# A change to a kernel

A Trainium2 kernel in raw Bass. Each change is traced through the code before it is run; then its result is given, and at the end why.

## The inputs

From the reference program:

~~~python
kernel_name = 'mk_vit_tower_postln_d2_tok_img1024_r4_d6d796'
~~~

The reference program's inputs, by name, type and shape:

~~~text
x: float32 [16, 96, 96, 3]
L0_tok_W_proj: float32 [256, 768]
L0_tok_b_proj: float32 [256]
L0_tok_pos_emb: float32 [36, 256]
L0_attn_Wq: float32 [256, 256]
L0_attn_Wk: float32 [64, 256]
L0_attn_Wv: float32 [64, 256]
L0_attn_W1: float32 [1024, 256]
L0_attn_W2: float32 [256, 1024]
L0_ffn_fast_b: float32 [16, 16]
L0_ffn_w_fc: float32 [1024, 256]
L0_ffn_w_proj: float32 [256, 1024]
L0_ffn_u: float32 [1024, 16]
L0_ffn_v: float32 [16, 256]
L0_ffn_gate: float32 []
L1_attn_Wqkv: float32 [256, 768]
L1_attn_Wout: float32 [256, 256]
L1_ffn_ln_w: float32 [256]
L1_ffn_ln_b: float32 [256]
L1_ffn_router_w: float32 [256, 8]
L1_ffn_gate_w: float32 [8, 256, 512]
L1_ffn_up_w: float32 [8, 256, 512]
L1_ffn_down_w: float32 [8, 512, 256]
L1_ffn_sh_gate: float32 [256, 512]
L1_ffn_sh_up: float32 [256, 512]
L1_ffn_sh_down: float32 [512, 256]
~~~

## The kernel

This version passes the check below. Parts that the changes do not touch are left out, as marked.

~~~python
from contextlib import ExitStack
import numpy as np
import concourse.bass as bass
from concourse import mybir
ALU = mybir.AluOpType
ACT = mybir.ActivationFunctionType
F32 = mybir.dt.float32
F32R = mybir.dt.float32r
BF16 = mybir.dt.bfloat16
I32 = mybir.dt.int32
AX = mybir.AxisListType
P = 128
IMAGES = 16
SEQ = 36
TOK = IMAGES * SEQ
HALF = TOK // 2
PAD = 608
D = 256
DC = D // P
PATCH = 768
PC = PATCH // P
HID = 1024
HC = HID // P
HD = 16
KVW = 4 * HD
RANK = 16
TILE = 96
NT = TOK // TILE
# ... lines 29 to 32 left out
EW = 2 * DC * INNER + IC * D
# ... lines 34 to 38 left out
SETS = 4
# ... lines 40 to 42 left out
ROW = D + 1
# ... lines 44 to 51 left out
def program(nc, patches, w_patch, patch_bias, pos, qkv0, w1, w2, w_fc, w_proj, u, v, fast_b, gate, qkv1, w_out,
            ln_w, ln_b, ln_w_row, ln_b_row, router, experts, shared, consts, out):
    ctx = ExitStack()
    with ctx:
        def sb(name, shape, dt=F32):
            return ctx.enter_context(nc.sbuf_tensor(name, shape, dt))
        def sem(name):
            return ctx.enter_context(nc.semaphore(name))
# ... lines 60 to 81 left out
        fcT = sb("fcT", [P, DC, HID], F32R)
        w2_sb = nc.alloc_sbuf_tensor_at("w2_sb", [P, HC, D], F32, offset=next_place())
        projT = sb("projT", [P, HC, D], F32R)
        x_hi = rounded_at("x_hi", ex_base, 3 * EW, [DC, TOK])
        x_lo = rounded_at("x_lo", ex_base, 3 * EW + DC * TOK, [DC, TOK])
        t4 = rounded_at("t4", ex_base, 3 * EW + 2 * DC * TOK, [TOK])
        r_lo = rounded_at("r_lo", ex_base, 6 * EW, [HC, TOK])
        uT = rounded_at("uT", ex_base, 2 * EW + DC * HID, [HID])
        qkv1_sb = sb("qkv1_sb", [P, DC, 3 * D])
        wo_sb = sb("wo_sb", [P, DC, D])
        hT = sb("hT", [P, DC, PAD])
        BIG = HC * TOK
        r_hi = rounded_at("r_hi", next_place(), 0, [HC, TOK])
# ... lines 95 to 98 left out
        late = sb("late", [P, 4096])
        osb = late[:, 1536:2560].rearrange("p (n r d) -> p n r d", n=2, r=2)
        pflat = late[:, 2560:2560 + 32 * SEQ + 32]
        pT = pflat[:, 0:32 * SEQ].rearrange("p (t q i) -> p t q i", t=16, q=2)
        soft = sb("soft", [P, 2, 32, 64])
        oT = sb("oT", [P, DC, TOK])
        xT = sb("xT", [P, DC, TOK])
        tm = sb("tm", [P, NT, D])
        cst = sb("cst", [P, CONSTS])
        small = sb("small", [P, 512])
        _s = [0]
        def sm(n):
            a = _s[0]
            _s[0] += n
            return small[:, a:a + n]
        pbias = sb("pbias", [P, DC])
        pos_sb = sb("pos_sb", [P, DC, SEQ])
        u_sb = sb("u_sb", [P, HC, RANK])
        v_sb = sb("v_sb", [P, DC, RANK])
        fb_sb = sb("fb_sb", [RANK, RANK])
        gate_sb = sb("gate_sb", [P, 1])
        fb4 = under(4, HC * 4 * 32, 4, 32)[0:RANK]
        relus = xT[:, :, :].rearrange("p a b -> p (a b)").rearrange("p (n t) -> p n t", n=4)
        squares = under(4, (HC + 1) * 4 * 32, 4, HALF)
        u4 = under(4, 0, HC, 4 * 32).rearrange("p m (g r) -> p m g r", g=4)
        t1 = oT[0:RANK, 0, :]
        lnw = sb("lnw", [P, DC])
        lnb = sb("lnb", [P, DC])
        router_sb = sb("router_sb", [P, DC, EXPERTS])
        def const(name):
            a, n = CONST[name]
            return cst[:, a:a + n]
        ident, ones = const("ident"), const("ones")
        fc_scale, proj_scale = sm(HC), sm(DC)
        fc_half, fc_nhalf, proj_half, proj_nhalf = sm(HC), sm(HC), sm(DC), sm(DC)
        fc_rs = sm(HC)
        smax, srec = sm(32), sm(32)
        stats_all, mv_all, veps_all, rstd_all = sm(6 * NT), sm(2 * NT), sm(NT), sm(NT)
        stats, mv, veps, rstd = stats_all[:, 0:6 * TH], mv_all[:, 0:2 * TH], veps_all[:, 0:TH], rstd_all[:, 0:TH]
        veps2 = sm(TH)
        mhalf, rstd2 = sm(NT), sm(TH)
        raws = [xT[:, :, :].rearrange("p a b -> p (a b)"), late[:, 0:4 * HALF]]
        swp = tm[:, :, :].rearrange("p a b -> p (a b)")[:, 0:4 * HALF]
        below = late[:, 0:HID]
        xn = late[:, 0:NT * D].rearrange("p (a b) -> p a b", a=NT)
        xe = late[:, NT * D:NT * D + NT * ROW].rearrange("p (a b) -> p a b", a=NT)
        yt = late[:, NT * D:2 * NT * D].rearrange("p (a b) -> p a b", a=NT)
        empty = late[:, NT * D + NT * ROW:NT * D + NT * ROW + ROW]
# ... lines 147 to 165 left out
        ps = ctx.enter_context(nc.psum_tensor("ps", [P, 8, 512], F32))
        def bank(i):
            return ps[:, i, :]
# ... lines 169 to 175 left out
        h_ready = sem("h_ready")
# ... lines 177 to 194 left out
        up_done = sem("up_done")
        up_act = sem("up_act")
        relu_ready = sem("relu_ready")
        hi_ready = sem("hi_ready")
        sq_ready = sem("sq_ready")
        x_hi_ready = sem("x_hi_ready")
        x_lo_ready = sem("x_lo_ready")
        t_hi_ready = sem("t_hi_ready")
        t_lo_ready = sem("t_lo_ready")
        u_zero = sem("u_zero")
        fb_ready = sem("fb_ready")
        fb_zero = sem("fb_zero")
        mid_ready = sem("mid_ready")
        down_done = sem("down_done")
        x_ready = sem("x_ready")
        tm_done = sem("tm_done")
        rstd2_ready = sem("rstd2_ready")
        xn_ready = sem("xn_ready")
        var_ready = sem("var_ready")
        rstd_ready = sem("rstd_ready")
        tm_ready = sem("tm_ready")
        fm_done = sem("fm_done")
        tern_ready = sem("tern_ready")
        consts_set = sem("consts_set")
# ... lines 219 to 226 stand in the diff
        mask_ready = sem("mask_ready")
        sh_act = sem("sh_act")
        route_done = sem("route_done")
        score_t = sem("score_t")
        pos_ready = sem("pos_ready")
        xe_ready = sem("xe_ready")
        zero_ready = sem("zero_ready")
        slots_zero = sem("slots_zero")
        scattered = sem("scattered")
        slot_ld = [sem(f"slot_ld{s}") for s in range(SLOTS)]
        xs_done, xs_out = sem("xs_done"), sem("xs_out")
        gu_done, th_done, mids_ready = sem("gu_done"), sem("th_done"), sem("mids_ready")
        gated = sem("gated")
        hmT_done, hmT_out = sem("hmT_done"), sem("hmT_out")
        y_done, y_out = sem("y_done"), sem("y_out")
        y_st = [sem(f"y_st{i}") for i in range(2)]
        y_back = [sem(f"y_back{h}") for h in range(2)]
        half_set = sem("half_set")
# ... lines 245 to 269 left out
        def cols(H):
            return slice(H * HALF, (H + 1) * HALF)
        block = ctx.enter_context(nc.Block())
        def keys(H):
            return raws[H][:, 2 * HALF:4 * HALF].rearrange("p (c t) -> p c t", c=DC)
# ... lines 275 to 287 left out
        def h_at(stage, H):
            return 4 * stage + 2 * H + 2
        @block.sync
        def _(sp):
            def half_images(H):
                for j in range(3):
                    sp.dma_start(pat_sb[:, 2 * j:2 * j + 2, cols(H)],
                                 patches[2 * j:2 * j + 2, :, cols(H)].rearrange("k p t -> p k t")
# ... lines 296 to 301 left out
            for dst, src in ((u_sb[:], u), (v_sb[:], v), (fb_sb[:], fast_b),
# ... lines 303 to 326 left out
            for H in range(2):
                sp.dma_start(yt[0:TILE, TH * H:TH * H + TH, :],
                             routed[H * HALF:(H + 1) * HALF, :].rearrange("(t p) d -> p t d", p=TILE)
                             ).then_inc(y_back[H], 16)
            for H in range(2):
                sp.wait_ge(fin_ready, H + 1)
                sp.dma_start(out[H * HALF:(H + 1) * HALF, :].rearrange("(t p) d -> p t d", p=TILE),
# ... lines 334 to 336 left out
        def _(pool):
            nc.gpsimd.memset(hT[:, :, TOK:PAD], 0.0).then_inc(pads_zero, 1)
# ... lines 339 to 353 left out
            def rsqrt(n):
                pool.wait_ge(var_ready, n + 1)
                if n:
                    pool.wait_ge(tm_ready, n)
# ... lines 358 to 360 left out
            nc.gpsimd.memset(fb4[:, :, :], 0.0).then_inc(fb_zero, 1)
            pool.wait_ge(fb_zero, 1)
            pool.wait_ge(L["small"], 16 * 7)
            nc.gpsimd.tensor_copy(fb4[:, :, 0:RANK],
                                  fb_sb[:, :].unsqueeze(1).to_broadcast([RANK, 4, RANK])).then_inc(fb_ready, 1)
# ... lines 366 to 368 left out
            for i in range(2 * HC):
                pool.wait_ge(relu_ready, i + 1)
                if i >= 4:
                    pool.wait_ge(mid_ready, 2 * HC + i - 3)
                nc.gpsimd.tensor_tensor(squares[:, i % 4, :], relus[:, i % 4, :], relus[:, i % 4, :],
                                        ALU.mult).then_inc(sq_ready, 1)
            pool.wait_ge(up_done, 4 * HC)
# ... lines 376 to 425 left out
        def _(act):
            def rope_in(layer, H):
                n = 2 * layer + H
                for i in range(4):
                    act.wait_ge(qk_done, 4 * n + i + 1)
                    nc.scalar.activation(raws[H][:, i * HALF:(i + 1) * HALF], ps[:, i, 0:HALF], ACT.Copy,
                                         scale=0.25 if i < 2 else 1.0).then_inc(raw_out, 1)
            def v_in_grouped():
                act.wait_ge(v_ones, 2)
                act.wait_ge(ring_full, ring[("v", 0, 0)] + 1)
                for q in range(2):
                    for hh in range(2):
# ... lines 438 to 440 left out
                        last = nc.scalar.activation(dst[:, :, :, hh, :],
                                                    src.unsqueeze(2).to_broadcast([SEQ, 32, 2, HD]), ACT.Copy)
                last.then_inc(ring_free, 1)
            def v_in(s):
# ... lines 445 to 447 left out
                for q in range(2):
                    for hh in range(2):
# ... lines 450 to 452 left out
                        last = nc.scalar.activation(dst, src[:, :, :, HD * hh:HD * hh + HD], ACT.Copy)
# ... lines 454 to 459 left out
            def weights_in(n):
                for r in range(4):
# ... lines 462 to 464 left out
                    src = bank(ring_bank("p", n, r)).rearrange("p (t q i) -> p t q i", t=4, q=2)[:, :, :, 0:SEQ]
                    nc.scalar.activation(pT[:, 4 * r:4 * r + 4, :, :], src, ACT.Copy).then_inc(ring_free, 1)
            def heads_out(n):
                s = n % SETS
                act.wait_ge(ring_full, ring[("o", n)] + 1)
                nc.scalar.activation(oT[:, :, s * 4 * SEQ:(s + 1) * 4 * SEQ].rearrange("p c (b i) -> p c b i", i=SEQ),
                                     bank(ring_bank("o", n)).rearrange("p (c b i) -> p c b i", c=DC, b=4)[:, :, :, 0:SEQ],
                                     ACT.Copy).then_inc(ring_free, 1)
            def keys_in(layer, H):
                act.wait_ge(k_roped, 2 * layer + H + 1)
                nc.scalar.activation(k2[:, :, 1, cols(H)], keys(H), ACT.Copy,
                                     scale=const("odd")[:, 1:2]).then_inc(k_ready2, 1)
            def first_tanh(i):
                act.wait_ge(up_done, i + 1)
                nc.scalar.activation(mid[:, i % HC, cols(i // HC)], ps[:, i % 4, 0:HALF], ACT.Tanh,
                                     scale=0.5).then_inc(up_act, 1)
            def attention(layer):
                n0 = SETS * layer
                rope_in(layer, 0)
                if layer == 0:
                    keys_in(0, 0)
                    rope_in(0, 1)
                    softmax_exp(n0)
                    v_in_grouped()
                else:
# ... lines 490 to 494 left out
                    softmax_exp(n0)
                    v_in(3)
                weights_in(n0)
                softmax_exp(n0 + 1)
                weights_in(n0 + 1)
                keys_in(layer, 1)
                heads_out(n0)
                softmax_exp(n0 + 2)
                weights_in(n0 + 2)
                heads_out(n0 + 1)
                softmax_exp(n0 + 3)
# ... lines 506 to 508 left out
                weights_in(n0 + 3)
                heads_out(n0 + 2)
# ... lines 511 to 514 left out
            for i in range(4, HC):
                first_tanh(i)
            heads_out(SETS - 1)
            for i in range(HC, 2 * HC):
                first_tanh(i)
            def ternary_out(r):
                act.wait_ge(tern_done, r + 1)
                if r < 4:
                    dst = fcT[:, r // 2, (r % 2) * 512:(r % 2) * 512 + 512]
                else:
                    dst = projT[:, 2 * (r - 4):2 * (r - 4) + 2, :].rearrange("p a b -> p (a b)")
                nc.scalar.activation(dst, bank(r % 4), ACT.Copy).then_inc(tern_out, 1)
            def x_high(H):
                for m in range(2):
                    act.wait_ge(fm_done, 2 * H + m + 1)
                    nc.scalar.activation(x_hi[:, m, cols(H)], ps[:, 4 + 2 * H + m, 0:HALF],
                                         ACT.Copy).then_inc(x_hi_ready, 1)
            for r in range(4):
                ternary_out(r)
# ... lines 534 to 558 stand in the diff
                act.wait_ge(up_done, 4 * HC + 2 * i + 1)
                nc.scalar.activation(shmid[:, i % IC, cols(i // IC)], ps[:, up_bank(i, 0), 0:HALF], ACT.Tanh,
                                     scale=0.5).then_inc(sh_act, 1)
            def experts_rows(pair):
                act.wait_ge(xe_done, pair + 1)
                for t in (2 * pair, 2 * pair + 1):
                    nc.scalar.activation(xe[0:TILE, t, 0:D], ps[0:TILE, xe_bank(t), (t % 2) * D:(t % 2) * D + D],
                                         ACT.Copy, scale=score[0:TILE, t:t + 1]).then_inc(xe_ready, 1)
            shared_tanh(0)
            shared_tanh(1)
            act.wait_ge(max_ready, 1)
            nc.scalar.activation(score[0:TILE, :], lmax[0:TILE, :], ACT.Tanh, scale=0.5).then_inc(score_t, 1)
            act.wait_ge(score_ready, 1)
            for pair in range(3):
                experts_rows(pair)
            for i in range(2, 2 * IC):
                shared_tanh(i)
            def tokens_out(s):
                act.wait_ge(xs_done, s + 1)
                if s >= 2:
                    act.wait_ge(gu_done, s - 1)
                nc.scalar.activation(xsT[:, s % 2, :, :], bank(0)[:, 0:2 * SLOT].rearrange("p (c t) -> p c t", c=DC),
                                     ACT.Copy).then_inc(xs_out, 1)
            def gate_tanh(s):
# ... lines 583 to 585 left out
                nc.scalar.activation(mids[:, s % 2, :], bank(1 + 2 * (s % 2)), ACT.Tanh, scale=0.5).then_inc(th_done, 1)
# ... lines 587 to 589 left out
            for s in range(SLOTS):
# ... lines 591 to 593 left out
                nc.scalar.activation(hmT[:, s % 2, :, :], bank(5).rearrange("p (c t) -> p c t", c=IC),
                                     ACT.Copy).then_inc(hmT_out, 1)
# ... lines 596 to 602 left out
                nc.scalar.activation(yout[:, s % 2, :], bank(6)[:, 0:D], ACT.Copy).then_inc(y_out, 1)
        @block.vector
        def _(dve):
# ... lines 606 to 611 left out
            def embedding(H, m):
                dve.wait_ge(embedded, 2 * H + m + 1)
                V.scalar_tensor_tensor(
                    hT[:, m, cols(H)].rearrange("p (b t) -> p b t", t=SEQ),
                    ps[:, 4 + 2 * H + m, 0:HALF].rearrange("p (b t) -> p b t", t=SEQ), pbias[:, m:m + 1],
                    pos_sb[:, m, :].unsqueeze(1).to_broadcast([P, 8, SEQ]), ALU.add, ALU.add).then_inc(h_ready, 1)
# ... lines 618 to 620 left out
            def ternary_scale(nat, half, nhalf, scale, name):
                dve.wait_ge(L[name], 16)
                link(V.tensor_reduce(scale, nat, AX.X, ALU.add, apply_absolute_value=True))
                link(V.tensor_scalar(scale, scale, 1.0 / nat.shape[2], 1e-5, ALU.mult, ALU.max))
                V.tensor_scalar(half, scale, 0.5, None, ALU.mult)
                link(V.tensor_scalar(nhalf, scale, -0.5, None, ALU.mult))
# ... lines 627 to 653 left out
            def rope_add(n):
# ... lines 655 to 657 left out
                k = raw[:, 2 * HALF:4 * HALF]
                V.tensor_tensor(k, k, swp[:, 2 * HALF:4 * HALF], ALU.add).then_inc(k_roped, 1)
                if n == 2:
                    dve.wait_ge(down_done, 8)
                V.tensor_tensor(qT[:, :, cols(n % 2)], raw[:, 0:2 * HALF].rearrange("p (a t) -> p a t", a=2),
                                swp[:, 0:2 * HALF].rearrange("p (a t) -> p a t", a=2), ALU.add).then_inc(roped, 1)
                dve.wait_ge(k_roped, n + 1)
            def rope_k(layer, H):
                V.tensor_scalar(k2[:, :, 0, cols(H)], keys(H), const("odd")[:, 0:1], None,
# ... lines 667 to 690 left out
            def attention(layer):
                n, n0 = 2 * layer, SETS * layer
# ... lines 693 to 702 left out
                scores_max(n0)
                rope_sin(n + 1)
                scores_max(n0 + 1)
                rope_cos(n + 1)
                scores_norm(n0)
                rope_add(n + 1)
                rope_k(layer, 1)
                scores_max(n0 + 2)
                scores_norm(n0 + 1)
                if layer == 0:
                    ternary_scale(fc_nat, fc_half, fc_nhalf, fc_scale, "fc")
                scores_max(n0 + 3)
                scores_norm(n0 + 2)
                if layer == 0:
                    for b in range(3):
                        fc_block(b)
                    first_gate(0)
                    first_gate(1)
                    fc_block(3)
                    first_gate(2)
                    first_gate(3)
# ... lines 724 to 729 stand in the diff
            def first_gate(i):
                dve.wait_ge(up_act, i + 1)
                m = mid[:, i % HC, cols(i // HC)]
                V.scalar_tensor_tensor(m, m, 1.0, ps[:, i % 4, 0:HALF], ALU.add, ALU.mult).then_inc(mid_ready, 1)
            def residual(n, H, scale=None):
                for m in range(2):
                    dve.wait_ge(down_done, 4 * n + 2 * H + m + 1)
                    s = 1.0 if scale is None else scale(m)
                    V.scalar_tensor_tensor(xT[:, m, cols(H)], ps[:, model(n, H) + m, 0:HALF], s, hT[:, m, cols(H)],
                                           ALU.mult, ALU.add).then_inc(x_ready, 1)
            def moments(src, n, twice=False):
                for t in range(TH):
                    last = V.bn_stats(stats[0:TILE, 6 * t:6 * t + 6], src(t))
                link(last)
                for t in range(TH):
                    last = V.bn_aggr(mv[0:TILE, 2 * t:2 * t + 2], stats[0:TILE, 6 * t:6 * t + 6])
                link(last)
                if twice:
# ... lines 748 to 755 left out
            def norm(n, H):
# ... lines 757 to 761 left out
                for t in range(TH):
                    last = normalize(tm[0:TILE, TH * H + t, :], rows_of(n, H, t), t)
                last.then_inc(tm_ready, 1)
            def moments_twice(H):
                dve.wait_ge(tm_done, 5 + H)
                if H:
                    dve.wait_ge(rstd2_ready, H)
                moments(lambda t: rows_of(2, H, t), 4 + H, True)
                dve.wait_ge(var_ready, 5 + H)
                if H:
                    dve.wait_ge(ratio_ready, H)
                link(V.reciprocal(veps[0:TILE, :], veps[0:TILE, :]))
                V.scalar_tensor_tensor(q4[0:TILE, :], veps2[0:TILE, :], 4.0, veps[0:TILE, :], ALU.mult,
                                       ALU.mult).then_inc(q4_ready, 1)
            def norm_twice(H):
                dve.wait_ge(o_done, 2 * SETS)
                dve.wait_ge(rstd2_ready, H + 1)
                for t in range(TH):
                    last = V.tensor_scalar(xn[0:TILE, TH * H + t, :], rows_of(2, H, t), mv[0:TILE, 2 * t:2 * t + 1],
                                           rstd2[0:TILE, t:t + 1], ALU.subtract, ALU.mult)
                last.then_inc(xn_ready, 1)
            def feature_major(n, H):
                for m in range(2):
                    dve.wait_ge(fm_done, 4 * n + 2 * H + m + 1)
                    V.tensor_copy(hT[:, m, cols(H)], ps[:, 4 + 2 * H + m, 0:HALF]).then_inc(h_ready, 1)
            def x_low(H):
                for m in range(2):
                    dve.wait_ge(x_hi_ready, 2 * H + m + 1)
                    V.tensor_tensor(x_lo[:, m, cols(H)], ps[:, 4 + 2 * H + m, 0:HALF],
                                    x_hi[:, m, cols(H)].bitcast(F32), ALU.subtract).then_inc(x_lo_ready, 1)
            def t_low(H):
# ... lines 793 to 799 stand in the diff
                dve.wait_ge(sq_ready, i + 1)
                r = (slice(None), i % HC, cols(i // HC))
                V.tensor_tensor(r_lo[r], squares[:, i % 4, :], r_hi[r].bitcast(F32),
                                ALU.subtract).then_inc(mid_ready, 1)
            attention(0)
            dve.wait_ge(L["small"], 16 * 7)
            for i in range(4, 2 * HC):
                first_gate(i)
                if i in (4, 6, 8):
                    fc_block(3 + i // 2)
            ternary_scale(proj_nat, proj_half, proj_nhalf, proj_scale, "proj")
            for b in range(DC):
                ternary(proj_nat, proj_half, proj_nhalf, b, HC + b)
            link(V.reciprocal(fc_rs, fc_scale))
            link(V.tensor_scalar(fc_rs, fc_rs, gate_sb[:, 0:1], None, ALU.mult))
            link(V.tensor_tensor(u_sb[:], u_sb[:], fc_rs.unsqueeze(2).to_broadcast([P, HC, RANK]), ALU.mult))
            dve.wait_ge(u_zero, 1)
            B4 = [P, HC, 2, RANK]
            whole = u_sb[:, :, :].unsqueeze(2).to_broadcast(B4)
            u_hi, u_lo = u4[:, :, 0:2, 0:RANK].bitcast(F32R), u4[:, :, 2:4, 0:RANK].bitcast(F32R)
            link(V.tensor_copy(u_hi, whole))
            V.tensor_tensor(u_lo, whole, u4[:, :, 0:2, 0:RANK], ALU.subtract).then_inc(u_ready, 1)
            residual(0, 0, lambda m: 0.5)
            norm(0, 0)
            residual(0, 1, lambda m: 0.5)
            x_low(0)
            feature_major(0, 0)
            norm(0, 1)
            for H in range(2):
                t_low(H)
                for i in range(HC * H, HC * H + HC):
                    square_low(i)
# ... lines 832 to 838 stand in the diff
            norm(1, 1)
            feature_major(1, 1)
            attention(1)
            def shared_gate(i):
                dve.wait_ge(sh_act, i + 1)
                m = shmid[:, i % IC, cols(i // IC)]
                link(V.scalar_tensor_tensor(m, m, 1.0, ps[:, up_bank(i, 0), 0:HALF], ALU.add, ALU.mult))
                dve.wait_ge(up_done, 4 * HC + 2 * i + 2)
                V.scalar_tensor_tensor(m, m, 0.5, ps[:, up_bank(i, 1), 0:HALF], ALU.mult,
                                       ALU.mult).then_inc(mid_ready, 1)
            def experts_input(H):
                for m in range(2):
# ... lines 851 to 857 stand in the diff
            moments_twice(1)
            norm_twice(1)
            shared_gate(0)
            experts_input(1)
            T8 = [TILE, NT, EXPERTS]
            def t8(a):
                return a[0:TILE, :].rearrange("p (t e) -> p t e", e=EXPERTS)
            iota = const("iota")[0:TILE, :].unsqueeze(1).to_broadcast(T8)
            logits = ps[0:TILE, 3, 0:NT * EXPERTS].rearrange("p (t e) -> p t e", e=EXPERTS)
            dve.wait_ge(route_done, 2)
            V.tensor_reduce(lmax[0:TILE, :], logits, AX.X, ALU.max).then_inc(max_ready, 1)
            dve.wait_ge(max_ready, 1)
            link(V.tensor_tensor(t8(gt8), logits, lmax[0:TILE, :].unsqueeze(2).to_broadcast(T8), ALU.is_lt))
            link(V.scalar_tensor_tensor(t8(gt8), t8(gt8), float(EXPERTS), iota, ALU.mult, ALU.add))
            link(V.tensor_reduce(eidx[0:TILE, :], t8(gt8), AX.X, ALU.min))
            V.tensor_tensor(t8(ohot), iota, eidx[0:TILE, :].unsqueeze(2).to_broadcast(T8),
                            ALU.is_equal).then_inc(ohot_ready, 1)
            V.tensor_scalar(here1[0:TILE, :], eidx[0:TILE, :], float(SLOT), float(PART), ALU.mult, ALU.add)
# ... lines 876 to 914 left out
            def base(t):
                dve.wait_ge(shdown_done, t + 1)
                V.scalar_tensor_tensor(tm[0:TILE, t, :], xn[0:TILE, t, :], ratio[0:TILE, t:t + 1],
# ... lines 918 to 921 left out
            def slot_rows():
                for s in range(SLOTS):
                    dve.wait_ge(slot_ld[s], 16)
                back = slot_x[:, :, D:ROW].rearrange("p s o -> p (s o)")
                link(V.scalar_tensor_tensor(ids8, back, float(TOK), const("slot"), ALU.is_ge, ALU.mult))
                V.scalar_tensor_tensor(yidx[:, :], ids8, float(SLOT), back, ALU.mult,
                                       ALU.add).then_inc(yidx_ready, 1)
            slot_rows()
            for s in range(SLOTS):
                dve.wait_ge(th_done, s + 1)
                h = mids[:, s % 2, :]
                V.scalar_tensor_tensor(h, h, 1.0, bank(1 + 2 * (s % 2)), ALU.add, ALU.mult).then_inc(gated, 1)
                dve.wait_ge(gated, s + 1)
                V.scalar_tensor_tensor(h, h, 0.5, bank(2 + 2 * (s % 2)), ALU.mult, ALU.mult).then_inc(mids_ready, 1)
            for t in range(EARLY, NT):
                base(t)
            def sums(H):
                dve.wait_ge(y_back[H], 16)
                for t in range(TH * H, TH * H + TH):
                    dve.wait_ge(base_ready, t + 1)
                    V.tensor_tensor(yt[0:TILE, t, :], yt[0:TILE, t, :], tm[0:TILE, t, :],
# ... lines 943 to 964 left out
        def _(pe):
            mm, tr = nc.tensor.matmul, nc.tensor.transpose
            def embed(H, m, k):
                pe.wait_ge(L[f"wp{k}"], 16)
                pe.wait_ge(L[f"patches{3 * H + k // 2}"], 16)
                last = mm(ps[:, 4 + 2 * H + m, 0:HALF], wp_sb[:, k, m * P:(m + 1) * P], pat_sb[:, k, cols(H)],
# ... lines 971 to 983 left out
            def projections(layer, H, w, stage):
                pe.wait_ge(h_ready, h_at(stage, H))
                if H:
                    pe.wait_ge(raw_out, 4 * (2 * layer + 1))
                for i in range(4):
                    for k in range(DC):
                        last = mm(ps[:, i, 0:HALF], w[:, k, i * P:(i + 1) * P], hT[:, k, cols(H)],
                                  start=(k == 0), stop=(k == DC - 1))
                    last.then_inc(qk_done, 1)
            def grouped_values(w):
                into = ring_place("v", 0, 0)
                for b in range(IMAGES):
                    for k in range(DC):
                        last = mm(ps[64 * (b % 2):64 * (b % 2) + SEQ, into, (b // 2) * KVW:(b // 2 + 1) * KVW],
                                  hT[:, k, SEQ * b:SEQ * b + SEQ], w[:, k, 2 * D:2 * D + KVW],
# ... lines 999 to 1004 left out
            def set_values(s):
                into = ring_place("v", 1, s)
                for r in range(2):
                    for q in range(2):
                        b = 4 * s + 2 * r + q
                        for k in range(DC):
                            last = mm(ps[64 * q:64 * q + SEQ, into, r * D:(r + 1) * D],
                                      hT[:, k, SEQ * b:SEQ * b + SEQ], qkv1_sb[:, k, 2 * D:3 * D],
                                      start=(k == 0), stop=(k == DC - 1))
                last.then_inc(ring_full, 1)
            def scores(n):
# ... lines 1016 to 1018 left out
                for g in range(4):
                    mm(ps[:, g, 0:8 * SEQ], mask_bf[:, 0:P],
                       mask_bf[:, P:P + SEQ].unsqueeze(1).to_broadcast([P, 8, SEQ]), start=True, stop=False)
                for r in range(2):
                    for c in range(DC):
                        for q in range(2):
                            b = 4 * s + 2 * r + q
                            at = (2 * r + c) * 2 * SEQ
                            for g in range(4):
                                rows = slice(32 * g, 32 * g + 32)
                                last = mm(ps[64 * q:64 * q + SEQ, g, at:at + 2 * SEQ],
                                          qT[rows, c, SEQ * b:SEQ * b + SEQ], k2[rows, c, :, SEQ * b:SEQ * b + SEQ],
                                          start=False, stop=(r == 1 and c == 1))
                last.then_inc(s_done, 1)
            def weights(n):
                for r in range(4):
                    into = bank(ring_place("p", n, r))
# ... lines 1036 to 1041 left out
            def values(n):
# ... lines 1043 to 1047 left out
                for r in range(2):
                    for c in range(DC):
                        for g in range(4):
                            t = 4 * g + 2 * r + c
                            h = 8 * c + 2 * g
                            for q in range(2):
                                at = (2 * t + q) * SEQ
                                last = mm(ps[64 * q:64 * q + 64, 6 + r, h * (HD + 1):(h + 2) * (HD + 1)],
# ... lines 1056 to 1058 left out
            def heads(n):
                pe.wait_ge(o_norm, n + 1)
                into = bank(ring_place("o", n))
                for r in range(2):
                    for c in range(DC):
                        at = c * 2 * P + r * P
                        last = tr(into[:, at:at + P], osb[:, n % 2, r, c * P:(c + 1) * P], ident)
                last.then_inc(ring_full, 1)
            def attention(layer, w, stage, between, before_last, in_last=None):
                n0 = SETS * layer
# ... lines 1069 to 1081 left out
                pe.wait_ge(pads_zero, 2 + layer)
                scores(n0)
                if layer:
                    set_values(3)
                else:
                    grouped_values(w)
                scores(n0 + 1)
                weights(n0)
                values(n0)
                weights(n0 + 1)
                pe.wait_ge(roped, 2 * layer + 2)
                pe.wait_ge(k_ready, 2 * layer + 2)
                pe.wait_ge(k_ready2, 2 * layer + 2)
                scores(n0 + 2)
                heads(n0)
                values(n0 + 1)
                scores(n0 + 3)
                weights(n0 + 2)
                heads(n0 + 1)
# ... lines 1101 to 1110 stand in the diff
                        if m == 0:
                            wait(k)
                        last = mm(ps[:, model(n, H) + m, 0:HALF], w[:, k, m * P:(m + 1) * P], src[:, k, cols(H)],
                                  start=(k == 0), stop=(k == depth - 1))
                    last.then_inc(down_done, 1)
            def token_major(n, H):
                pe.wait_ge(x_ready, 4 * n + 2 * H + 2)
                for t in range(TH):
                    for m in range(2):
                        at = (t % 2) * D + m * P
                        last = tr(ps[0:TILE, model(n, H) + t // 2, at:at + P],
                                  xT[:, m, H * HALF + t * TILE:H * HALF + (t + 1) * TILE], ident)
                last.then_inc(tm_done, 1)
            def back(n, H, src):
                for m in range(2):
                    for t in range(TH):
                        last = tr(ps[:, third(H, m) if n == 2 else normed(n, H) + m, t * TILE:(t + 1) * TILE],
                                  src[0:TILE, TH * H + t, m * P:(m + 1) * P], ident[0:TILE, 0:TILE])
                    last.then_inc(fm_done, 1)
            pe.wait_ge(L["qkv0"], 16)
            def first_up(i):
# ... lines 1132 to 1134 left out
                for k in range(DC):
                    last = mm(ps[:, i % 4, 0:HALF], w1_sb[:, k, m * P:(m + 1) * P], oT[:, k, cols(H)],
                              start=(k == 0), stop=(k == DC - 1))
                last.then_inc(up_done, 1)
# ... lines 1139 to 1147 left out
            heads(SETS - 1)
# ... lines 1149 to 1153 left out
            down(0, 1, w2_sb, mid, HC, lambda k: pe.wait_ge(mid_ready, HC + k + 1), chunks=(0,))
            token_major(0, 0)
            down(0, 1, w2_sb, mid, HC, lambda k: None, chunks=(1,))
            def transpose_ternary(r):
                pe.wait_ge(tern_ready, 4 * (r % 2) + 4 if r < 4 else HC + DC)
                if r >= 4:
                    pe.wait_ge(tern_out, r - 3)
                for j in range(4):
                    if r < 4:
                        k, m = r // 2, 4 * (r % 2) + j
                        src = fc_nat[:, m, k * P:(k + 1) * P]
                    else:
                        k, m = 2 * (r - 4) + j // 2, j % 2
                        src = proj_nat[:, m, k * P:(k + 1) * P]
                    last = tr(ps[:, r % 4, j * P:(j + 1) * P], src, ident)
                last.then_inc(tern_done, 1)
            for r in range(4):
                transpose_ternary(r)
            pe.wait_ge(tm_ready, 1)
            back(0, 0, tm)
# ... lines 1174 to 1216 stand in the diff
                        if m == 0:
                            pe.wait_ge(mid_ready, (2 + H) * HC + k + 1)
                        for x in (r_hi, r_lo):
                            last = mm(ps[:, 4 + 2 * H + m, 0:HALF], projT[:, k, m * P:(m + 1) * P],
# ... lines 1221 to 1229 stand in the diff
            def second_half_back():
                pe.wait_ge(tm_ready, 4)
                back(1, 1, tm)
            pe.wait_ge(L["qkv1"], 16)
            def first_half_out():
                pe.wait_ge(L["wo"], 16)
                pe.wait_ge(ring_free, ring[("o", SETS + 1)] + 1)
                pe.wait_ge(s_sub, 4 * SETS)
                down(2, 0, wo_sb, oT, DC, lambda k: None)
            attention(1, qkv1_sb, 2, second_half_back, first_half_out, lambda: token_major(2, 0))
            heads(2 * SETS - 1)
            pe.wait_ge(ring_free, ring[("o", 2 * SETS - 1)] + 1)
            down(2, 1, wo_sb, oT, DC, lambda k: None)
            pe.wait_ge(xn_ready, 1)
            back(2, 0, xn)
            token_major(2, 1)
            def shared_up(i):
                H, m = i // IC, i % IC
                pe.wait_ge(h_ready, h_at(3, H))
                if i >= 2:
                    pe.wait_ge(mid_ready, 4 * HC + i - 1)
                for g, at in ((0, GATE0), (1, UP0)):
                    for k in range(DC):
                        last = mm(ps[:, up_bank(i, g), 0:HALF],
                                  sh[:, at + k * INNER + m * P:at + k * INNER + (m + 1) * P], hT[:, k, cols(H)],
                                  start=(k == 0), stop=(k == DC - 1))
                    last.then_inc(up_done, 1)
            def shared_down(t):
                for k in range(IC):
                    last = mm(ps[0:TILE, shared_bank(t), 0:D], shmid[:, k, t * TILE:(t + 1) * TILE],
                              sh[:, DOWN0 + k * D:DOWN0 + (k + 1) * D], start=(k == 0), stop=(k == IC - 1))
                last.then_inc(shdown_done, 1)
            def route(H):
                pe.wait_ge(h_ready, h_at(3, H))
                for t in range(TH * H, TH * H + TH):
                    for k in range(DC):
                        last = mm(ps[0:TILE, 3, t * EXPERTS:(t + 1) * EXPERTS], hT[:, k, t * TILE:(t + 1) * TILE],
                                  router_sb[:, k, :], start=(k == 0), stop=(k == DC - 1))
                last.then_inc(route_done, 1)
            def rows_back(pair):
                for t in (2 * pair, 2 * pair + 1):
                    for m in range(DC):
                        at = (t % 2) * D + m * P
                        last = tr(ps[0:TILE, xe_bank(t), at:at + P], hT[:, m, t * TILE:(t + 1) * TILE], ident)
# ... lines 1274 to 1278 left out
            back(2, 1, xn)
# ... lines 1280 to 1284 left out
            for e in range(NT):
                mm(ps[:, 5, NT * EXPERTS:(NT + 1) * EXPERTS], ones[0:TILE, :], ohot[0:TILE, e * EXPERTS:(e + 1) * EXPERTS],
                   start=(e == 0), stop=(e == NT - 1))
            mm(ps[0:TILE, 5, 0:NT * EXPERTS], const("tri")[0:TILE, :], ohot[0:TILE, :], start=True, stop=False)
            for d in range(1, NT):
                last = mm(ps[0:TILE, 5, d * EXPERTS:NT * EXPERTS], ones[0:TILE, 0:TILE],
# ... lines 1291 to 1299 left out
            def slot_tokens(s):
# ... lines 1301 to 1303 left out
                for c in range(DC):
                    last = tr(bank(0)[:, c * P:(c + 1) * P], slot_x[:, s, c * P:(c + 1) * P], ident)
                last.then_inc(xs_done, 1)
            def slot_up(s, part):
# ... lines 1308 to 1316 left out
                for g, at, k in steps:
                    into, begin = bank(1 + 2 * (s % 2) + g), at + k * INNER
                    mm(into[0:PART, :], xsT[:, s % 2, k, 0:PART], ex[:, bass.ds(expert[s] * EW + begin, INNER)],
                       start=(k == 0), stop=(k == DC - 1))
                    last = mm(into[PART:SLOT, :], xsT[:, s % 2, k, PART:SLOT],
# ... lines 1322 to 1324 left out
            def slot_middle(s):
# ... lines 1326 to 1328 left out
                for c in range(IC):
                    last = tr(bank(5)[:, c * P:(c + 1) * P], mids[:, s % 2, c * P:(c + 1) * P], ident)
                last.then_inc(hmT_done, 1)
            def slot_down(s):
# ... lines 1333 to 1335 left out
                for k in range(IC):
                    begin = DOWN0 + k * D
                    mm(bank(6)[0:PART, 0:D], hmT[:, s % 2, k, 0:PART], ex[:, bass.ds(expert[s] * EW + begin, D)],
                       start=(k == 0), stop=(k == IC - 1))
                    last = mm(bank(6)[PART:SLOT, 0:D], hmT[:, s % 2, k, PART:SLOT],
# ... lines 1341 to 1386 left out
def kernel(x, L0_tok_W_proj, L0_tok_b_proj, L0_tok_pos_emb, L0_attn_Wq, L0_attn_Wk, L0_attn_Wv, L0_attn_W1,
# ... lines 1388 to 1394 left out
    def heads(w):
        return np.repeat(a(w).reshape(4, HD, D), 4, axis=0).reshape(D, D).T
# ... lines 1397 to 1399 left out
    rows = {
# ... lines 1401 to 1404 left out
        "qkv0": chunked(np.concatenate([a(L0_attn_Wq).T, heads(L0_attn_Wk), a(L0_attn_Wv).T], axis=1)),
# ... lines 1406 to 1427 left out
    for name, v in rows.items():
# ... lines 1429 to 1435 left out
~~~

## The check

Each version is built for the chip and then run in the instruction-level simulator with its race detector on. The run must end, and the outputs must be finite and agree with the reference within bounds. A version can fail by a data race, a semaphore race, a deadlock, NaN or inf, wrong values, a read of memory that it has not written, or a refusal by the build. The simulator fills memory that was never written with NaN and refuses most reads of bytes that still belong to an earlier tile.

## Change 1, to the kernel above

~~~diff
--- before.py
+++ after.py
@@ -219,8 +219,10 @@
         tern_done = sem("tern_done")
         tern_out = sem("tern_out")
         u_ready = sem("u_ready")
-        r_done = sem("r_done")
-        r_out = sem("r_out")
+        u_done = sem("u_done")
+        u_out = sem("u_out")
+        t_done = sem("t_done")
+        t1_ready = sem("t1_ready")
         vb_zero = sem("vb_zero")
         v_ones = sem("v_ones")
         p_pad = sem("p_pad")
@@ -534,25 +536,34 @@
             x_high(0)
             for r in range(4, 8):
                 ternary_out(r)
-            for r in range(2):
-                act.wait_ge(r_done, r + 1)
-                nc.scalar.activation(uT[:, r * 512:(r + 1) * 512], bank(r), ACT.Copy).then_inc(r_out, 1)
-            for H in range(2):
-                act.wait_ge(r_done, 3 + 2 * H)
-                nc.scalar.activation(t1[:, cols(H)], ps[0:RANK, 2, 0:HALF], ACT.Copy).then_inc(r_out, 1)
-                act.wait_ge(r_done, 4 + 2 * H)
-                nc.scalar.activation(t4[:, cols(H)], ps[:, 3, 0:HALF], ACT.Copy).then_inc(t_hi_ready, 1)
-                for i in range(HC * H, HC * H + HC):
-                    act.wait_ge(up_done, 2 * HC + i + 1)
-                    if i >= 4:
-                        act.wait_ge(sq_ready, i - 3)
-                    nc.scalar.activation(relus[:, i % 4, :], ps[:, i % 4, 0:HALF], ACT.Relu,
-                                         scale=fc_scale[:, i % HC:i % HC + 1]).then_inc(relu_ready, 1)
-                    act.wait_ge(relu_ready, i + 1)
-                    nc.scalar.activation(r_hi[:, i % HC, cols(H)], relus[:, i % 4, :],
-                                         ACT.Square).then_inc(hi_ready, 1)
-                    if i == 2:
-                        x_high(1)
+            def u_rows(r):
+                act.wait_ge(u_done, r + 1)
+                nc.scalar.activation(uT[:, r * 512:(r + 1) * 512], bank(r), ACT.Copy).then_inc(u_out, 1)
+            def low_rank(H):
+                act.wait_ge(t_done, 2 * H + 1)
+                nc.scalar.activation(t1[:, cols(H)], ps[0:RANK, 4 + 2 * H, 0:HALF], ACT.Copy).then_inc(t1_ready, 1)
+            def high_part(H):
+                act.wait_ge(t_done, 2 * H + 2)
+                nc.scalar.activation(t4[:, cols(H)], ps[:, 5 + 2 * H, 0:HALF], ACT.Copy).then_inc(t_hi_ready, 1)
+            low_rank(0)
+            u_rows(0)
+            high_part(0)
+            u_rows(1)
+            for i in range(2 * HC):
+                act.wait_ge(up_done, 2 * HC + i + 1)
+                if i >= 4:
+                    act.wait_ge(sq_ready, i - 3)
+                nc.scalar.activation(relus[:, i % 4, :], ps[:, i % 4, 0:HALF], ACT.Relu,
+                                     scale=fc_scale[:, i % HC:i % HC + 1]).then_inc(relu_ready, 1)
+                act.wait_ge(relu_ready, i + 1)
+                nc.scalar.activation(r_hi[:, i % HC, cols(i // HC)], relus[:, i % 4, :],
+                                     ACT.Square).then_inc(hi_ready, 1)
+                if i == 2:
+                    x_high(1)
+                if i == 5:
+                    low_rank(1)
+                if i == 7:
+                    high_part(1)
             attention(1)
             heads_out(2 * SETS - 1)
             def shared_tanh(i):
@@ -724,6 +735,7 @@
                     fc_block(4)
                 else:
                     residual(2, 0)
+                    moments_twice(0)
                 scores_norm(n0 + 3)
             def fc_block(b):
                 ternary(fc_nat, fc_half, fc_nhalf, b, b - 1)
@@ -793,7 +805,7 @@
                 dve.wait_ge(t_hi_ready, H + 1)
                 for g in (1, 3):
                     rows = slice(32 * g, 32 * g + 32)
-                    V.tensor_tensor(t4[rows, cols(H)], ps[rows, 3, 0:HALF], t4[rows, cols(H)].bitcast(F32),
+                    V.tensor_tensor(t4[rows, cols(H)], ps[rows, 5 + 2 * H, 0:HALF], t4[rows, cols(H)].bitcast(F32),
                                     ALU.subtract).then_inc(t_lo_ready, 1)
             def square_low(i):
                 dve.wait_ge(hi_ready, i + 1)
@@ -832,7 +844,8 @@
                     if i == 1:
                         x_low(1)
                         feature_major(0, 1)
-            residual(1, 0, lambda m: proj_scale[:, m:m + 1])
+                    if i == HC + 3:
+                        residual(1, 0, lambda m: proj_scale[:, m:m + 1])
             norm(1, 0)
             residual(1, 1, lambda m: proj_scale[:, m:m + 1])
             feature_major(1, 0)
@@ -851,7 +864,6 @@
                     dve.wait_ge(fm_done, 8 + 2 * H + m + 1)
                     V.tensor_scalar(hT[:, m, cols(H)], ps[:, third(H, m), 0:HALF], lnw[:, m:m + 1],
                                     lnb[:, m:m + 1], ALU.mult, ALU.add).then_inc(h_ready, 1)
-            moments_twice(0)
             norm_twice(0)
             residual(2, 1)
             experts_input(0)
@@ -1101,10 +1113,10 @@
                 values(n0 + 2)
                 before_last()
                 weights(n0 + 3)
-                heads(n0 + 2)
                 if in_last:
                     in_last()
                 values(n0 + 3)
+                heads(n0 + 2)
             def down(n, H, w, src, depth, wait, chunks=(0, 1)):
                 for m in chunks:
                     for k in range(depth):
@@ -1174,43 +1186,60 @@
             token_major(0, 1)
             for r in range(4, 8):
                 transpose_ternary(r)
-            pe.wait_ge(tern_out, 6)
-            pe.wait_ge(u_ready, 1)
-            for r in range(2):
+            def low_rank(H):
+                pe.wait_ge(h_ready, h_at(1, H))
+                pe.wait_ge(x_lo_ready, 2 * H + 2)
+                for k in range(DC):
+                    last = mm(ps[0:RANK, 4 + 2 * H, 0:HALF], v_sb[:, k, :], hT[:, k, cols(H)], start=(k == 0),
+                              stop=(k == 1))
+                last.then_inc(t_done, 1)
+            def mixed(H):
+                pe.wait_ge(fb_ready, 1)
+                pe.wait_ge(t1_ready, H + 1)
+                mm(ps[:, 5 + 2 * H, 0:HALF], fb4[:, :, :].rearrange("p g r -> p (g r)"), t1[:, cols(H)], start=True,
+                   stop=True).then_inc(t_done, 1)
+            def u_rows(r):
+                pe.wait_ge(tern_out, 5 + r)
+                pe.wait_ge(u_ready, 1)
                 for j in range(4):
                     last = tr(bank(r)[:, j * P:(j + 1) * P], u4[:, 4 * r + j, :, :].rearrange("p g r -> p (g r)"),
                               ident)
-                last.then_inc(r_done, 1)
+                last.then_inc(u_done, 1)
+            def fc_part(i):
+                m = i % HC
+                if i >= 4:
+                    pe.wait_ge(relu_ready, i - 3)
+                for k in range(DC):
+                    for x in (x_hi, x_lo):
+                        mm(ps[:, i % 4, 0:HALF], fcT[:, k, m * P:(m + 1) * P], x[:, k, cols(i // HC)],
+                           start=(k == 0 and x is x_hi), stop=False)
+            def u_part(i):
+                m, H = i % HC, i // HC
+                pe.wait_ge(t_lo_ready, 2 * H + 2)
+                mm(ps[:, i % 4, 0:HALF], uT[:, m * P:(m + 1) * P], t4[:, cols(H)], start=False,
+                   stop=True).then_inc(up_done, 1)
+            low_rank(0)
+            u_rows(0)
+            u_rows(1)
+            mixed(0)
             pe.wait_ge(tern_out, 8)
-            pe.wait_ge(r_out, 2)
-            pe.wait_ge(fb_ready, 1)
-            for H in range(2):
-                if H:
-                    pe.wait_ge(relu_ready, HC)
-                pe.wait_ge(h_ready, h_at(1, H))
-                for k in range(DC):
-                    last = mm(ps[0:RANK, 2, 0:HALF], v_sb[:, k, :], hT[:, k, cols(H)], start=(k == 0), stop=(k == 1))
-                last.then_inc(r_done, 1)
-                pe.wait_ge(r_out, 3 + H)
-                mm(ps[:, 3, 0:HALF], fb4[:, :, :].rearrange("p g r -> p (g r)"), t1[:, cols(H)], start=True,
-                   stop=True).then_inc(r_done, 1)
-                pe.wait_ge(x_lo_ready, 2 * H + 2)
-                for m in range(HC):
-                    i = HC * H + m
-                    if m == 3:
-                        pe.wait_ge(t_lo_ready, 2 * H + 2)
-                    if m >= 4:
-                        pe.wait_ge(relu_ready, i - 3)
-                    for k in range(DC):
-                        for x in (x_hi, x_lo):
-                            mm(ps[:, i % 4, 0:HALF], fcT[:, k, m * P:(m + 1) * P], x[:, k, cols(H)],
-                               start=(k == 0 and x is x_hi), stop=False)
-                    pe.wait_ge(t_lo_ready, 2 * H + 2)
-                    mm(ps[:, i % 4, 0:HALF], uT[:, m * P:(m + 1) * P], t4[:, cols(H)], start=False,
-                       stop=True).then_inc(up_done, 1)
-                    if i == 2:
-                        pe.wait_ge(tm_ready, 2)
-                        back(0, 1, tm)
+            pe.wait_ge(u_out, 2)
+            for i in range(4):
+                fc_part(i)
+            pe.wait_ge(tm_ready, 2)
+            back(0, 1, tm)
+            for i in range(4):
+                u_part(i)
+            for i in range(4, HC):
+                fc_part(i)
+                u_part(i)
+                if i == 5:
+                    low_rank(1)
+            mixed(1)
+            for i in range(HC, HC + 4):
+                fc_part(i)
+            for i in range(HC, HC + 4):
+                u_part(i)
             def down_parts(H, chunks=(0, 1)):
                 for m in chunks:
                     for k in range(HC):
@@ -1221,9 +1250,11 @@
                                       x[:, k, cols(H)], start=(k == 0 and x is r_hi), stop=(k == HC - 1 and x is r_lo))
                     last.then_inc(down_done, 1)
             down_parts(0)
-            down_parts(1, chunks=(0,))
+            for i in range(HC + 4, 2 * HC):
+                fc_part(i)
+                u_part(i)
             token_major(1, 0)
-            down_parts(1, chunks=(1,))
+            down_parts(1)
             pe.wait_ge(tm_ready, 3)
             back(1, 0, tm)
             token_major(1, 1)
~~~

### Trace

1. Hunks in order.
 - Semaphores: `r_done`, `r_out` go; `u_done`, `u_out`, `t_done`, `t1_ready` come.
 - ACT: `u_rows` reads banks 0 and 1 into `uT`; `low_rank` reads bank 4+2H into `t1`; `high_part` reads bank 5+2H into `t4`; one loop of 16 does relu and square, with `x_high(1)` after i=2, `low_rank(1)` after 5 and `high_part(1)` after 7.
 - DVE attention: `moments_twice(0)` moves in front of `scores_norm(n0 + 3)` in layer 1.
 - `t_low`: bank 3 becomes 5+2H.
 - DVE loop: `residual(1, 0, ...)` moves from after the loop to i == HC+3 = 11. It reads PSUM and `hT` and writes `xT`.
 - The later `moments_twice(0)` is removed.
 - PE attention: `heads(n0 + 2)` moves behind `values(n0 + 3)`.
 - PE MLP: new order of `low_rank`, `u_rows`, `mixed`, `fc_part`, `u_part`, with banks 0 to 3 for up and 4 to 7 for low rank.
 - `down_parts(0)` now precedes up steps 12 to 15; `down_parts(1)` is whole, after `token_major(1, 0)`.

2. Can the start of the low-rank chain hang? PE `low_rank(0)` waits `h_ready` 6 and `x_lo_ready` 2. DVE gives four `h_ready` in the embedding, then `x_low(0)` and `feature_major(0, 0)`, before `norm(0, 1)`. PE then does `u_rows(0)` (tern_out 5), `u_rows(1)` (tern_out 6) and `mixed(0)` (t1_ready 1). ACT runs `low_rank(0)` on t_done 1, `u_rows(0)` on u_done 1, `high_part(0)` on t_done 2, `u_rows(1)` on u_done 2. Each wait is met by an earlier item of the other queue. It proceeds.

3. Are banks 4 and 5 free for it? Their readers are `x_high(0)`, `x_low(0)` and `feature_major(0, 0)`. x_lo_ready 2 follows x_hi_ready 2, and h_ready 6 follows both copies. The definitions of `model` and `normed` are left out, but the printed reads name 4+2H+m. For H=1, h_ready 8 and x_lo_ready 4 cover banks 6 and 7 the same way. These `pe.wait_ge` lines close it.

4. Interleaved groups: `fc_part(0..3)` opens banks 0, 1, 2, 3, then `back(0, 1, tm)` writes elsewhere, then `u_part(0..3)` adds with `start=False`. The Trainium skill's page on PSUM says that a first matmul clears bits in its own 2 KiB bank only, so each open group keeps its bits. Banks 0 and 1 are emptied by u_out 2, and 2 and 3 by tern_out 8. `fc_part(4)` waits relu_ready 1, the read of bank 0. Good.

5. H=1: PE `low_rank(1)` after `u_part(5)` waits h_ready 8. DVE gives that after `square_low(1)`; `x_low(1)` there needs x_hi_ready 4 from ACT after i=2. ACT gets up_done 17 to 19 from `u_part(0..2)`, gated by t_lo_ready 2. ACT `low_rank(1)` comes after i=5 and needs t_done 3; `mixed(1)` needs t1_ready 2; ACT `high_part(1)` needs t_done 4; `t_low(1)` needs t_hi_ready 2; `u_part(8)` needs t_lo_ready 4. No cycle.

6. `down_parts(0)` writes banks 4 and 5 and waits mid_ready 17 to 24: 16 from `first_gate` and 8 from `square_low(0..7)`. Bank 4's `t1` read is behind t1_ready 1 and bank 5's reads behind t_lo_ready 2, both already waited for by PE. Clean. It gives down_done 5 and 6.

7. Now `residual(1, 0)` at i=11. It waits down_done 5 and 6, which PE gives before `fc_part(12)`, so there is no hang. What does it write? `V.scalar_tensor_tensor(xT[:, m, cols(H)], ...)`: for m=0 xT[:, 0, 0:288], for m=1 xT[:, 1, 0:288]. But `relus = xT[:, :, :].rearrange("p a b -> p (a b)").rearrange("p (n t) -> p n t", n=4)`. A partition of `xT` holds 2*576 = 1152 elements, so each relu slot is 288. Slot 0 is flat 0:288, which is xT[:, 0, 0:288]; slot 2 is flat 576:864, which is xT[:, 1, 0:288]. The residual writes exactly slots 0 and 2.

8. Are these slots still in use after i=11? Earlier users are done: i=8 (slot 0) and i=10 (slot 2) have their Pool reads behind sq_ready 9 and 11, and their ACT reads behind hi_ready, which DVE waited for in `square_low`. But ACT still has i=12 (slot 0) and i=14 (slot 2) to write. ACT i=12 waits `up_done` 29 and `sq_ready` 9, then writes `relus[:, 0, :]`. up_done 29 comes from `u_part(12)`, which PE issues right after `down_parts(0)`; `fc_part(12)` waits relu_ready 9 only, and `u_part(12)` waits t_lo_ready 4. None of these waits for x_ready.

9. Is there some other edge from DVE's residual to ACT i=12? sq_ready 9 is a Pool signal; Pool at i=12 waits relu_ready 13 and mid_ready 16+12-3 = 25, given by `square_low(8)`, before the residual. In the other direction, DVE waits at the residual only for down_done 5 and 6, before up_done 29. So the DVE write of xT[:, 0, 0:288] and the ACT write of relu slot 0 are unordered. Slot 2 at i=14: sq_ready 11 and up_done 31; `fc_part(14)` waits relu_ready 11. It does not wait for x_ready either, so that pair is unordered too.

10. The removed placement: after the loop, `square_low(15)` had waited sq_ready 16 and hi_ready 16, so every relu slot was dead. That protection is lost. Further on, PE `token_major(1, 0)` waits x_ready 6 and reads xT[:, m, 0:288]. PE issues it after `u_part(15)`, with at most relu_ready 12 waited for, so ACT's writes of slots 0 and 2 are unordered with this read as well. ACT would often have put relu data over the residual, so values would be wrong too; Pool could also square residual data.

11. Remaining: the `moments_twice(0)` move needs tm_done 5 from `token_major(2, 0)`, which PE issues before `values(n0 + 3)`. The wait lines of `scores_norm` and `weights` are left out; the 17-column `values` output and `o_norm` suggest that normalisation follows the values, so a hang is not shown. `heads(n0 + 2)` moved later; the ring bookkeeping is left out.

12. Weighing: the low-rank reordering holds on semaphores and banks. The early residual into `xT`, while `relus` aliases it for i=12 and 14, is unordered on every schedule. Wrong values would be the consequence, but with the race detector on the conflict should be reported first. The forecast is a data race in SBUF between VectorE's residual (or TensorE's transposes of it) and ScalarE's relu writes.

Verdict before the run: it fails with a data race (chance of passing: 4 in 100).

### Result

The version failed with a data race.

~~~text
RaceCondition: Single-core race (core 0)
WRITE(xT) without proper synchronization with prior op WRITE(xT) which is DVE instruction #134, but this WRITE is only synchronized with DVE instructions through #129.
Prior Instruction I-1030 : DVE TensorScalarPtr wait:S[down_done]>=5 out=[dt.float32@xT_set:[[1152, 128], [1, 288]]] in=[dt.float32@ps_set+2048:[[4096, 128], [1, 288]], dt.float32@small_set+8:[[512, 128], [1, 1]], dt.float32@hT_set:[[1216, 128], [1, 288]]] op0=AluOpType.mult reverse0=False op1=AluOpType.add reverse1=False apply_transpose=False is_tensor_scalar_addr=False is_scalar_tensor_tensor=True is_tensor_tensor_scan=False negate_second_output=False  update:S[x_ready]++1
Current Instruction I-515 : ACT Activation wait:S[sq_ready]>=9 out=[dt.float32@xT_set:[[1152, 128], [1, 288]]] in=[dt.float32@ps_set:[[4096, 128], [1, 288]], 0, dt.float32@small_set+4:[[512, 128], [1, 1]], 0] func=ActivationFunctionType.Relu  update:S[relu_ready]++1
~~~

## Trying a fix

Steps 7 to 9 of the trace found this. The prior write is `residual(1, 0, ...)` for m=0, the `down_done` 5 instruction; the current one is ScalarE's `ACT.Relu` at i=12, waiting `sq_ready` 9. A repair must place the residual after i=14, the last user of slot 2.

~~~diff
--- before.py
+++ after.py
@@ -845,5 +845,5 @@
                         x_low(1)
                         feature_major(0, 1)
-                    if i == HC + 3:
+                    if i == HC + 6:
                         residual(1, 0, lambda m: proj_scale[:, m:m + 1])
             norm(1, 0)
~~~

After `square_low(14)` VectorE has waited for `hi_ready` 15 and `sq_ready` 15, so ScalarE and Pool are done with slots 0 and 2. The last step uses slot 3, `xT[:, 1, 288:576]`, outside this residual. No cycle appears: `token_major(1, 0)` waits `x_ready` 6 behind `u_part(15)`, and `square_low(15)` needs nothing after it. The risk is a hidden fault around the moved `moments_twice(0)` and `heads(n0 + 2)`, whose ring lines are left out. Chance of passing: 84 in 100.

The patched version passed the check.

The run confirms order and values in the simulator; the patched version was not run on a chip. The patch cures the fault and keeps the residual in the loop, three trips later, so it now stands behind `square_low(12)` to `square_low(14)` in VectorE's queue instead of ahead of them. "A repair must place the residual after i=14" is too strong: the m=0 half writes slot 0 alone and could follow `square_low(12)`. No run tested `moments_twice(0)` or `heads(n0 + 2)` alone.

## Why change 1 failed

The deciding rule comes from the code's aliasing: a view and its base are the same bytes, so a residual into `xT` must be ordered against each use of every relu slot that it covers, and neither may overwrite the other before it is read. Before the change, the whole loop stood in front of it, and its last `square_low(15)` had waited for `sq_ready` 16 and `hi_ready` 16. The Trainium skill's overview says that engines run in parallel unless a semaphore orders them, so a chip could lose the residual before `token_major(1, 0)` transposes it; not run.

The trace in hindsight. The forecast of a data race was right. Steps 7, 8 and 9 decided it and hold. Step 11 rested on left-out lines (`scores_norm`, the ring bookkeeping). The patched version keeps the moved `moments_twice(0)` and the later `heads(n0 + 2)`, so those doubts are settled for the check. The further conflicts named, slot 2 at i=14 and the transposes of `token_major(1, 0)`, rest on the same aliasing and the same missing order. They are gone in the patched version, where the residual comes after i=14 and the transposes wait for `x_ready` 6.

To carry over. When a write is moved from behind a loop into it, list every view that aliases its output and check that each use of those bytes in the loop's remaining trips, on any engine, is ordered against it and does not overwrite it before it is read.
